# A change to a kernel

A Trainium2 kernel in raw Bass. Each change is traced through the code before it is run; then its result is given, and at the end why.

## The inputs

From the reference program:

~~~python
kernel_name = 'mk_flamingo_gated_d1_seqx_r2_279a30'
~~~

The reference program's inputs, by name, type and shape:

~~~text
x: float32 [8, 512, 512]
ctx_1024: float32 [8, 512, 512]
mask_SxS2_bk1: bool [512, 512]
g_xattn: float32 [1]
g_ffn: float32 [1]
L0_xattn_q_w: float32 [512, 512]
L0_xattn_q_b: float32 [512]
L0_xattn_k_w: float32 [512, 512]
L0_xattn_k_b: float32 [512]
L0_xattn_v_w: float32 [512, 512]
L0_xattn_v_b: float32 [512]
L0_xattn_o_w: float32 [512, 512]
L0_xattn_o_b: float32 [512]
L0_ffn_W_r: float32 [512, 512]
L0_ffn_W_k: float32 [512, 512]
L0_ffn_W_v: float32 [512, 512]
L0_ffn_mu_r: float32 [512]
L0_ffn_mu_k: float32 [512]
~~~

## The kernel

This version passes the check below. Parts that the changes do not touch are left out, as marked.

~~~python
from contextlib import ExitStack
import concourse.bass as bass
from concourse import mybir
F32 = mybir.dt.float32
F32R = mybir.dt.float32r
BF16 = mybir.dt.bfloat16
U8 = mybir.dt.uint8
I32 = mybir.dt.int32
ALU = mybir.AluOpType
ACT = mybir.ActivationFunctionType
P = 128
B, S, D = 8, 512, 512
NH, HD = 16, 32
CH = D // P
TT = S // P
GH = P // HD
GROUPS = NH // GH
TILES = GH * TT
EPS = 1e-5
SCALE = 1.0 / float(HD) ** 0.5
MASKED = 2.0 ** 100
RSQRT_MAGIC = float(0x5F3759DF)
NEWTON = 3
TERMS = 3
END = TILES + 1
def parts(kind, n, *steps):
    return {step: [(kind, n, part, len(steps))] for part, step in enumerate(steps)}
PE_SIDE = [
# ... lines 29 to 33 left out
def out_side(pe_side, lag):
    table = [{} for _ in range(GROUPS)]
    for c in range(GROUPS):
        for step, items in pe_side[c].items():
            for kind, n, part, of in items:
                if part == of - 1:
                    at = step + 1 + (lag if kind != "V" else 0)
                    table[c].setdefault(at if at < TILES else END, []).append((kind, n))
    return table
def prepare_at(nb):
    first, then = nb - 2, nb - 1
    if nb == 1:
        return {(0, 1, 15): ("xT", 2), (0, 2, 0): ("xT", 3)}
    return {(first, 3, 0): ("rows", 0), (first, 3, 2): ("rows", 1), (first, 3, 10): ("rows", 2),
            (first, 3, 12): ("rows", 3), (first, 3, 14): ("xT", 0), (then, 0, 3): ("xT", 1), (then, 0, 10): ("store", 0),
            (then, 0, 14): ("spread", 0), (then, 1, 10): ("xT", 2), (then, 1, 12): ("xT", 3)}
def stats_at(nb):
    return (None, None, (0, 0, 5), (0, 0, 9)) if nb == 1 else (
        (nb - 2, 3, 7), (nb - 2, 3, 9), (nb - 1, 0, 3), (nb - 1, 0, 5))
DIVIDE_STEP = 12
C_ITEMS, T_ITEMS = [("C", n) for n in range(CH)], [("T", n) for n in range(TT)]
PROLOGUE = C_ITEMS + T_ITEMS + [("K", 0), ("Q", 0), ("V", 0)]
SECOND = {(0, 0, 1): "K", (0, 0, 3): "Q"}
PE_SIDE_LAST = [PE_SIDE[0], PE_SIDE[1], parts("V", 3, *range(0, 6)), {}]
PE_SIDES = [PE_SIDE, PE_SIDE_LAST]
ORDER, ORDER_LAST = ([item for c in range(GROUPS) for item in
                      [i[:2] for step in range(END) for i in pe_side[c].get(step, []) if i[2] == 0] + [("R", c)]]
                     for pe_side in PE_SIDES)
ORDERS = [PROLOGUE] + [ORDER] * (B - 1) + [ORDER_LAST]
HI_SIDE, LO_SIDE = ([out_side(pe_side, lag) for pe_side in PE_SIDES] for lag in (0, 1))
S_BANKS, SIDE_BANKS = 3, 2
SM_RING, P_RING = 4, 4
AHEAD_S, AHEAD_P = 3, 2
HEAD = 1
DMA_HEAD = 16
BANDS = 3
UNIT = 256
UM = UNIT // P
LAST_SIDE = {
# ... lines 73 to 75 left out
LAST_RESIDUAL, LAST_STATS, LAST_NORM = ((2, 13), (2, END)), (2, END), (3, 3)
LAST_TURNED = ((3, 5), (3, 6))
LAST_DIFFERENCE, LAST_MIXED, LAST_SECOND_RESIDUAL = (3, 9), (3, 11), (3, 14)
LAST_BY_ACT = ((3, 4), (3, 10))
def build(nc, x, ctxT, mask, g_xattn, g_ffn, wq, bq, wk, bk, wv, bv, wo, bo, wr, wkk, wvv, mur, muk, ident_d, xT_d, out,
# ... lines 81 to 84 left out
    def sem(name):
        return keep.enter_context(nc.semaphore(name))
    def sb(stack, name, shape, dt=F32):
        return stack.enter_context(nc.sbuf_tensor(name, shape, dt))
    with keep:
        banks = [keep.enter_context(nc.psum_tensor(f"bank{i}", [P, 512], F32)) for i in range(8)]
# ... lines 91 to 133 left out
        def halves(name, *shape):
            return [sb(stage2, f"{name}{h}", [P, *shape]) for h in range(2)]
        def pair(name):
            return [sb(stage2, f"{name}_{part}", [P, CH, UNIT], F32R) for part in ("hi", "lo")]
# ... lines 138 to 177 left out
        x_ld, c_ld = [sem(f"x_ld{t}") for t in range(TT)], sem("c_ld")
        rows_ld, xT_ld = [sem("rows_ld0"), sem("rows_ld1")], [sem("xT_ld0"), sem("xT_ld1")]
        mr_copy, mr_st, mr_ld = sem("mr_copy"), sem("mr_st"), sem("mr_ld")
        x_mid, x_hat, x_hi, x_lo = sem("x_mid"), sem("x_hat"), sem("x_hi"), sem("x_lo")
        ct_hi, ct_lo = sem("ct_hi"), sem("ct_lo")
        bn_done, mv_done, root_chain, xhat_done = sem("bn_done"), sem("mv_done"), sem("root_chain"), sem("xhat_done")
        side_mm, side_hi, side_done = sem("side_mm"), sem("side_hi"), sem("side_done")
        part_st = [[sem(f"{n}_{part}_st") for part in ("hi", "lo")] for n in "qk"]
        stacked = [sem(f"{n}_stacked") for n in "qk"]
        copied = [[sem(f"{n}_copied_head{j}") for j in range(GH)] for n in "qk"]
        rows1_ld, rings_set, root_first = sem("rows1_ld"), sem("rings_set"), sem("root_first")
        second_mm, second_hi, second_lo = ([sem(f"{n}_second_{what}") for n in "qk"] for what in ("mm", "hi", "lo"))
        pv_mm = sem("pv_mm")
        s_mm, s_min, p_exp, p_tr = sem("s_mm"), sem("s_min"), sem("p_exp"), sem("p_tr")
        pt_out = [sem("pt_out_even"), sem("pt_out_odd")]
        rden_ready, rden_st, rden_ld, ctx_done = sem("rden_ready"), sem("rden_st"), sem("rden_ld"), sem("ctx_done")
        ctx_st = [sem("ctx_st0"), sem("ctx_st1")]
        w2_ld, w2r_ld = [sem("w2_ld0"), sem("w2_ld1")], sem("w2r_ld")
        o_last = [sem("o_last0"), sem("o_last1")]
        w2_hi_done, w2_lo_done = ([sem(f"w2_{what}_done{n}") for n in range(4)] for what in ("hi", "lo"))
        c2_ld, x2_ld = [sem("c2_ld0"), sem("c2_ld1")], [sem("x2_ld0"), sem("x2_ld1")]
        c2_hi, c2_lo, xb_done = sem("c2_hi"), sem("c2_lo"), sem("xb_done")
        o_mm, x1_done, bn2_done, mv2_done = sem("o_mm"), sem("x1_done"), sem("bn2_done"), sem("mv2_done")
        root_chain2, xh_done, t_mm, xT_done, carry_done = (
            sem("root_chain2"), sem("xh_done"), sem("t_mm"), sem("xT_done"), sem("carry_done"))
        diff_done, mix_done, mixhi_done, mixlo_done = sem("diff_done"), [sem("mixk"), sem("mixr")], [
            sem("mixk_hi"), sem("mixr_hi")], [sem("mixk_lo"), sem("mixr_lo")]
        k_mm, r_mm, v_mm = sem("k_mm"), sem("r_mm"), sem("v_mm")
        relu_done, kact_done, kacthi_done, kactlo_done, recept_done = (
            sem("relu_done"), sem("kact_done"), sem("kacthi_done"), sem("kactlo_done"), sem("recept_done"))
        y_done, o_done = sem("y_done"), sem("o_done")
        out_st = [sem("out_st0"), sem("out_st1")]
        def number(b, item, kinds):
            at = 0 if b is None else b + 1
            before = sum(len([i for i in order if i[0] in kinds]) for order in ORDERS[:at])
            return before + [i for i in ORDERS[at] if i[0] in kinds].index(item)
        def side_no(b, item):
            return number(b, item, "CTKQVR")
        def side_bank_of(b, item):
            if (b, item) == (None, ("V", 0)):
                return first_v_bank
            if item in T_ITEMS:
                return turn_bank[item[1]]
            if (b, item) == (B - 1, ("R", GROUPS - 1)):
                return r_bank[0]
            return side_bank[side_no(b, item) % SIDE_BANKS]
        o_bank = [side_bank_of(B - 1, item) for item in (("V", GROUPS - 1), ("R", GROUPS - 2))]
        def mm_no(b, item):
            return number(b, item, "TKQVR")
        def hi_no(b, item):
            return number(b, item, "CTKQ")
        def done(number):
            return number + 1 + SIDE_BANKS
        def listed(table, b, c, step):
            return table[is_last(b)][c].get(step, [])
        def is_last(b):
            return b == B - 1
        def column_parts(b, h, m):
            if is_last(b) and h == 1 and m == UM - 1:
                return slice(0, UNIT), slice(UNIT, D)
            return (slice(0, D),)
        def by_dve(b, c, i):
            return i % 2 == 0 and not (is_last(b) and (c, i) in LAST_BY_ACT)
        def tile_no(b, c, i):
            return b * (GROUPS * TILES) + (c * TILES + i)
        def where(c, i):
            c, i = c + i // TILES, i % TILES
            return c % 2, i // TT, i % TT
        def blocks(bank):
            return bank[:].rearrange("p (a t) -> p a t", a=TT)
        CHAIN, CHAIN_FIRST = 3 + 4 * NEWTON, 3 + 3 * NEWTON
        block = keep.enter_context(nc.Block())
        @block.sync
        def _(sp):
            def load_x(t):
                sp.dma_start(x_rows[:, t, :], x[bass.ds(t * P, P), :]).then_inc(x_ld[t], 16)
            def load_ctx(b):
                if b == 1:
                    sp.wait_ge(bn_done, 2 * TT)
                if b > 1:
                    sp.wait_ge(ct_lo, (b - 1) * CH)
                sp.dma_start(cT_raw[:], ctxT[bass.ds(b * D, D), :].rearrange("(a p) t -> p a t", p=P)).then_inc(c_ld, 16)
            def load_w(n, w):
                sp.dma_start(pT[:, n, :, :], w.rearrange("(a p) e -> p a e", p=P)).then_inc(w_ld[n], 16)
            for t in range(TT):
                load_x(t)
            sp.dma_start(ident[:], ident_d).then_inc(ident_ld, 16)
            load_w(1, wk)
            load_ctx(0)
            for t, a in ((bq_col, bq), (bk_col, bk)):
                sp.dma_start(t[:], a).then_inc(bias_ld, 16)
            load_w(0, wq)
            load_w(2, wv)
            sp.dma_start(mask_u8, mask.rearrange("(t p) k -> p t k", p=P)).then_inc(mask_ld, 16)
            sp.dma_start(bv_row[:], bv.to_broadcast([P, D])).then_inc(bv_ld, 16)
            for t, a in ((mur_col, mur), (muk_col, muk)):
                sp.dma_start(t[:], a).then_inc(small_ld, 16)
            sp.dma_start(gates[:, 0:1], g_xattn.to_broadcast([P, 1])).then_inc(small_ld, 16)
            sp.dma_start(gates[:, 1:2], g_ffn.to_broadcast([P, 1])).then_inc(small_ld, 16)
            sp.dma_start(tgbo[:], bo.to_broadcast([P, D])).then_inc(small_ld, 16)
            def copy_rows(which, j, bands, source):
                for band in bands:
                    sp.dma_start(stack[0][which][HD * band:HD * (band + 1), j, :].bitcast(F32),
                                 source[which][HD * j:HD * (j + 1), :].bitcast(F32)).then_inc(copied[which][j], 16)
            sp.wait_ge(side_done, done(side_no(None, ("C", CH - 1))))
            sp.dma_start(cT_raw[:], x[bass.ds(S, S), :].rearrange("(p t) c -> p t c", t=TT)).then_inc(rows1_ld, 16)
            sp.wait_ge(side_done, done(side_no(None, ("K", 0))))
            for j in range(GH):
                copy_rows(1, j, (0, 2), qk_hi)
                copy_rows(1, j, (1,), qk_lo)
            sp.wait_ge(side_done, done(side_no(None, ("Q", 0))))
            for j in range(2, GH):
                copy_rows(0, j, (0, 1), qk_hi)
                copy_rows(0, j, (2,), qk_lo)
            def store_second(kind):
                which = "QK".index(kind)
                sp.wait_ge(second_hi[which], 1)
                sp.dma_start(qk_dram[1, which, 0], qk_hi[which][:].bitcast(F32)).then_inc(part_st[which][0], 16)
                sp.wait_ge(second_lo[which], 1)
                sp.dma_start(qk_dram[1, which, 1], qk_lo[which][:].bitcast(F32)).then_inc(part_st[which][1], 16)
            def store(b, kind, n):
                which = "QK".index(kind)
                g = n if b is None else b * GROUPS + n
                sp.wait_ge(side_hi, hi_no(b, (kind, n)) + 1)
                sp.dma_start(qk_dram[g, which, 0], qk_hi[which][:].bitcast(F32)).then_inc(part_st[which][0], 16)
                sp.wait_ge(side_done, done(side_no(b, (kind, n))))
                sp.dma_start(qk_dram[g, which, 1], qk_lo[which][:].bitcast(F32)).then_inc(part_st[which][1], 16)
            def load_bands(g, kind):
                which = "QK".index(kind)
                sp.wait_ge(s_mm, (g - 1) * TILES + HEAD)
                for part in range(2):
                    sp.wait_ge(part_st[which][part], g * 16)
                    for band in range(BANDS):
                        if ((0, 0, 1), (0, 1, 0))[which][band] == part:
                            sp.dma_start(stack[g % 2][which][HD * band:HD * (band + 1), :, :].bitcast(F32),
                                         qk_dram[g, which, part].rearrange("(j d) t -> d j t", j=GH)).then_inc(
                                             stacked[which], 16)
            def load_turned(b, h):
                sp.dma_start(c_raw[h][:], ctx_dram[bass.ds(b * D, D), :].rearrange("(a p) t -> p a t", p=P)[
                    :, :, h * UNIT:(h + 1) * UNIT]).then_inc(c2_ld[h], 16)
            def load_rows(b, h):
                sp.dma_start(x_in[h][:], x[bass.ds(b * S + h * UNIT, UNIT), :].rearrange(
                    "(m p) c -> p m c", p=P)).then_inc(x2_ld[h], 16)
            W2 = (wo, wkk, wr, wvv)
            def load_w2r():
                sp.wait_ge(side_mm, mm_no(B - 1, ("V", 3)) + 1)
                sp.dma_start(w2r_raw[:], wr.rearrange("(a p) e -> p a e", p=P)).then_inc(w2r_ld, 16)
            def load_w2(n):
                if n == 3:
                    sp.wait_ge(w2_lo_done[0], 1)
                sp.dma_start(w2_raw[n % 3][:], W2[n].rearrange("(a p) e -> p a e", p=P)).then_inc(w2_ld[n % 3], 16)
            def load_first_xT(a):
                sp.wait_ge(side_done, done(side_no(None, ("T", TT - 1))))
                sp.dma_start(x_rows[:, 2 + a, :], xT_d[bass.ds(D + a * P, P), :]).then_inc(xT_ld[a], 16)
            def spread_first_rows():
                sp.wait_ge(mr_copy, 1)
                sp.wait_ge(root_chain, CHAIN)
                sp.dma_start(mr_dram[1].rearrange("(k p t) -> p k t", k=2, p=P), mean_rstd[:]).then_inc(mr_st, 16)
                sp.wait_ge(mr_st, 16)
                sp.dma_start(x_rows[:, 0:2, :].rearrange("p k t -> p (k t)"),
                             mr_dram[1:2, :].to_broadcast([P, 2 * S])).then_inc(mr_ld, 16)
            def store_context(b, c):
                sp.wait_ge(ctx_done, b * GROUPS + c + 1)
                sp.dma_start(ctx_dram[bass.ds(b * D + c * P, P), :], ctx_sb[:, c % 2, :]).then_inc(ctx_st[c % 2], 16)
            def store_rden(b, c):
                sp.wait_ge(side_done, done(side_no(b, ("R", c))))
                sp.dma_start(rden_dram[b * GROUPS + c].rearrange("(r q) -> r q", r=TILES),
                             rden_rows[c % 2]).then_inc(rden_st, 16)
            def spread_rden(g):
                sp.wait_ge(rden_st, (g + 1) * 16)
                sp.wait_ge(ctx_done, g)
                for j in range(GH):
                    sp.dma_start(rden_bc[j * HD:(j + 1) * HD, :],
                                 rden_dram[g:g + 1, j * S:(j + 1) * S].to_broadcast([HD, S])).then_inc(rden_ld, 16)
            def batch(b):
                more = not is_last(b)
                for c in range(GROUPS):
                    g = b * GROUPS + c
                    previous = (b, c - 1) if c else (b - 1, GROUPS - 1)
                    if c == 0 and b:
                        store(b - 1, "Q", 5)
                    if c == 1:
                        store(b, "Q", 2)
                    if c == 3 and more:
                        store(b, "K", 4)
                    if g:
                        store_rden(*previous)
                    if c == 0 and b == 0:
                        store_second("K")
                        load_bands(1, "K")
                        store_second("Q")
                        load_bands(1, "Q")
                    elif c < 3:
                        load_bands(g + 1, "K")
                        load_bands(g + 1, "Q")
                    elif more:
                        load_bands(g + 1, "Q")
                        load_bands(g + 1, "K")
                    if g:
                        spread_rden(g - 1)
                    if c == 0:
                        store(b, "K", 2)
                    if c == 1:
                        store(b, "Q", 3)
                    if c == 1 and not more:
                        load_turned(0, 0)
                        load_turned(0, 1)
                        load_w2(3)
                    if c == 2 and not more:
                        load_w2r()
                    if g:
                        store_context(*previous)
                    if c == 0 and more:
                        load_ctx(b + 1)
                    if c == 0 and b == 0:
                        for a in range(2):
                            load_first_xT(a)
                        spread_first_rows()
                    if c == 1:
                        store(b, "K", 3)
                    if c == 2 and more:
                        store(b, "Q", 4)
                    if c == 3 and more:
                        store(b, "K", 5)
                    if c == 0 and not more:
                        sp.wait_ge(x_lo, (B - 1) * CH)
                        sp.wait_ge(ct_lo, (B - 1) * CH)
                        load_w2(0)
                        load_w2(1)
                    if c == 1 and not more:
                        for which in range(2):
                            for part in range(2):
                                sp.wait_ge(part_st[which][part], (B * GROUPS - 1) * 16)
                        load_rows(0, 0)
                        load_rows(0, 1)
            for b in range(B):
                batch(b)
            sp.wait_ge(ctx_st[0], 16 * 2 * B + DMA_HEAD)
            sp.wait_ge(ctx_st[1], 16 * (2 * B - 1) + DMA_HEAD)
            store_rden(B - 1, GROUPS - 1)
            spread_rden(B * GROUPS - 1)
            def load_unit(u):
                b, h = u // 2, u % 2
                sp.wait_ge(c2_lo, u - 1)
                sp.wait_ge(x1_done, (u - 1) * UM)
                if is_last(b):
                    sp.wait_ge(ctx_st[1], 16 * 2 * B + DMA_HEAD)
                load_turned(b, h)
                load_rows(b, h)
            load_unit(2)
            def step2(b, h):
                u = b * 2 + h
                if u + 3 < 2 * B:
                    load_unit(u + 3)
                if b + h == 0:
                    store_context(B - 1, GROUPS - 1)
                if h and is_last(b):
                    for m in range(UM):
                        for part, cols in enumerate(column_parts(b, h, m)):
                            sp.wait_ge(o_last[m], part + 1)
                            sp.dma_start(out[bass.ds(b * S + h * UNIT + m * P, P), cols], o_sb[:, h, m, cols]).then_inc(
                                out_st[h], 16)
                    return
                sp.wait_ge(o_done, b * 2 + h + 1 + HEAD)
                sp.dma_start(out[bass.ds(b * S + h * UNIT, UNIT), :].rearrange("(m p) c -> p m c", p=P),
                             o_sb[:, h]).then_inc(out_st[h], 16)
            for b in range(B):
                step2(b, 0)
                step2(b, 1)
            sp.wait_ge(out_st[0], 16 * B + DMA_HEAD)
            sp.wait_ge(out_st[1], 16 * (B - 1 + UM + 1) + DMA_HEAD)
        @block.tensor
        def _(pe):
            def three_terms(dst, w_hi, w_lo, r_hi, r_lo, lhs, rhs, last=2, late=None):
                terms = [(w_hi, r_lo), (w_lo, r_hi), (w_hi, r_hi)]
                terms.append(terms.pop(last))
                for part, (left, right) in enumerate(terms):
                    if late and part == TERMS - 1:
                        late()
                    for a in range(CH):
                        mm = nc.tensor.matmul(dst, lhs(left, a), rhs(right, a), start=(part == 0 and a == 0),
                                              stop=(part == TERMS - 1 and a == CH - 1))
                return mm
            def share(total, part, of):
                return range(total * part // of, total * (part + 1) // of)
            def side(b, kind, n, part, of):
                item = (kind, n)
                bank = side_bank_of(b, item)
                if kind == "C":
                    return
                if part == 0 and kind != "T":
                    pe.wait_ge(side_done, side_no(b, item) + 1)
                if part == 0 and (b, kind, n) == (0, "V", 1):
                    pe.wait_ge(second_lo[0], 1)
                if (kind, n) == ("Q", 4):
                    pe.wait_ge(x_lo, b * CH + (share(CH * TERMS, part, of)[-1]) // TERMS + 1)
                if (kind, n) == ("K", 4):
                    pe.wait_ge(ct_lo, b * CH + (share(CH * TERMS, part, of)[-1]) // TERMS + 1)
                if kind == "T":
                    pe.wait_ge(xhat_done, n + 1)
                    for a in range(CH):
                        mm = nc.tensor.transpose(bank[:, a * P:(a + 1) * P], x_rows[:, n, a * P:(a + 1) * P], ident[:])
                if kind in "QK":
                    which = "QK".index(kind)
                    cols = slice((n % 4) * P, (n % 4 + 1) * P)
                    w_hi, w_lo, r_hi, r_lo = w1_hi[which], w1_lo[which], act_hi[which], act_lo[which]
                    for at in share(TERMS * CH, part, of):
                        left, right = ((w_hi, r_lo), (w_lo, r_hi), (w_hi, r_hi))[at % TERMS]
                        mm = nc.tensor.matmul(bank[:], left[:, at // TERMS, cols], right[:, at // TERMS, :],
                                              start=(at == 0), stop=(at == TERMS * CH - 1))
                if kind == "V":
                    for at in share(2 * TERMS * CH, part, of):
                        k, term, a = at // (TERMS * CH), at // CH % TERMS, at % CH
                        keys = 2 * (n % 2) + k
                        left, right = ((act_hi[1], w1_lo[2]), (act_lo[1], w1_hi[2]), (act_hi[1], w1_hi[2]))[term]
                        mm = nc.tensor.matmul(bank[:, k * UNIT:(k + 1) * UNIT], left[:, a, keys * P:(keys + 1) * P],
                                              right[:, a, n // 2 * UNIT:(n // 2 + 1) * UNIT],
                                              start=(term == 0 and a == 0), stop=(term == TERMS - 1 and a == CH - 1))
                if kind == "R":
                    if is_last(b) and n == GROUPS - 2:
                        pe.wait_ge(x1_done, 1)
                    pe.wait_ge(rden_ready, b * GROUPS + n + 1 + HEAD)
                    mm = nc.tensor.transpose(bank[0:TILES, 0:P], rden[:], ident[:])
                if part == of - 1:
                    mm.then_inc(side_mm, 1)
            def scores(b, c, i):
                slot, j, q = where(c, i)
                g = b * GROUPS + c + i // TILES
                if g == 0 and i % TT == 0:
                    for heads in copied:
                        pe.wait_ge(heads[j], BANDS * 16)
                if g and i % TILES == 0:
                    for bands in stacked:
                        pe.wait_ge(bands, g * BANDS * 16)
                pe.wait_ge(s_min, tile_no(b, c, i) + 1)
                nc.tensor.matmul(s_bank[tile_no(b, c, i) % S_BANKS][:], stack[slot][0][:, j, q * P:(q + 1) * P],
                                 stack[slot][1][:, j, :], start=True, stop=True).then_inc(s_mm, 1)
            def transpose_probs(b, c, i):
                pe.wait_ge(p_exp, tile_no(b, c, i) + 1 + SM_RING)
                if (b, c, i) == (0, 0, 1):
                    pe.wait_ge(side_done, done(side_no(None, ("V", 0))))
                pe.wait_ge(pt_out[i % 2], b * (GROUPS * TILES // 2) + (c * TILES + i) // 2 + HEAD)
                for a in range(TT):
                    mm = nc.tensor.transpose(pt_bank[i % 2][:, a * P:(a + 1) * P],
                                             probs[:, i % P_RING, a * P:(a + 1) * P], ident[:])
                mm.then_inc(p_tr, 1)
            def context(b, c):
                for s in range(2):
                    pe.wait_ge(pt_out[s], (b * GROUPS + c + 1) * (TILES // 2) + HEAD)
                pe.wait_ge(ctx_done, b * GROUPS + c)
                for a in range(TT):
                    for j in range(GH):
                        head = c * GH + j
                        mm = nc.tensor.matmul(pv_bank[j * HD:(j + 1) * HD, :], v_sb[:, a, head * HD:(head + 1) * HD],
                                              pT[:, j, a, :], start=(a == 0), stop=(a == TT - 1))
                mm.then_inc(pv_mm, 1)
            pe.wait_ge(ident_ld, 16)
            def product(which, n, bank, w, act_part, start=False, stop=False, ready=None):
                for a in range(CH):
                    if ready:
                        ready(a)
                    mm = nc.tensor.matmul(bank[:], w[which][:, a, n * P:(n + 1) * P], act_part[which][:, a, :],
                                          start=start and a == 0, stop=stop and a == CH - 1)
                return mm
            def first_values(keys):
                for act_part, w in ((act_hi, w1_hi), (act_lo, w1_hi), (act_hi, w1_lo)):
                    if w is w1_lo:
                        pe.wait_ge(w_lo_done, 3)
                    for a in range(CH):
                        mm = nc.tensor.matmul(first_v_bank[:, keys * UNIT:(keys + 1) * UNIT],
                                              act_part[1][:, a, keys * P:(keys + 1) * P], w[2][:, a, 0:UNIT],
                                              start=act_part is act_hi and w is w1_hi and a == 0,
                                              stop=w is w1_lo and a == CH - 1)
                return mm
            def chunk_rounded(a):
                pe.wait_ge(side_hi, hi_no(None, ("C", a)) + 1)
            def chunk_split(a):
                pe.wait_ge(side_done, done(side_no(None, ("C", a))))
            for t in range(TT):
                side(None, "T", t, 0, 1)
            k_first, q_first = side_bank_of(None, ("K", 0)), side_bank_of(None, ("Q", 0))
            pe.wait_ge(w_hi_done, 1)
            product(1, 0, k_first, w1_hi, act_hi, start=True, ready=chunk_rounded)
            pe.wait_ge(w_lo_done, 1)
            product(1, 0, k_first, w1_lo, act_hi)
            product(1, 0, k_first, w1_hi, act_lo, stop=True, ready=chunk_split).then_inc(side_mm, 1)
            product(1, 1, second_bank[1], w1_hi, act_hi, start=True)
            product(1, 1, second_bank[1], w1_lo, act_hi)
            product(1, 1, second_bank[1], w1_hi, act_lo, stop=True).then_inc(second_mm[1], 1)
            pe.wait_ge(w_hi_done, 2)
            pe.wait_ge(side_hi, hi_no(None, ("T", TT - 1)) + 1)
            product(0, 0, q_first, w1_hi, act_hi, start=True)
            pe.wait_ge(side_done, done(side_no(None, ("T", TT - 1))))
            product(0, 0, q_first, w1_hi, act_lo)
            pe.wait_ge(side_done, done(side_no(None, ("K", 0))))
            product(0, 1, second_bank[0], w1_hi, act_hi, start=True)
            pe.wait_ge(w_lo_done, 2)
            product(0, 0, q_first, w1_lo, act_hi, stop=True).then_inc(side_mm, 1)
            product(0, 1, second_bank[0], w1_hi, act_lo)
            product(0, 1, second_bank[0], w1_lo, act_hi, stop=True).then_inc(second_mm[0], 1)
            pe.wait_ge(w_hi_done, 3)
            first_values(0)
            for i in range(AHEAD_S):
                scores(0, 0, i)
            first_values(1).then_inc(side_mm, 1)
            scores(0, 0, AHEAD_S)
            def batch(b):
                for c in range(GROUPS):
                    for i in range(TILES):
                        if i and not (is_last(b) and c == GROUPS - 1 and i + AHEAD_S >= TILES):
                            scores(b, c, i + AHEAD_S)
                        for item in listed(PE_SIDES, b, c, i):
                            side(b, *item)
                        if is_last(b):
                            first_unit(c, i)
                        transpose_probs(b, c, i)
                    for item in listed(PE_SIDES, b, c, TILES):
                        side(b, *item)
# ... lines 596 to 601 left out
            def first_unit(c, i):
                for kind, n, part, of in LAST_SIDE.get(c, {}).get(i, []):
                    if kind == "X":
                        first_turned(n)
                    if kind == "O":
                        first_o_proj(n // UM, n % UM, part, of)
            def first_turned(m):
                if m == 0:
                    pe.wait_ge(x1_done, UM)
                if m == 1:
                    pe.wait_ge(side_done, done(side_no(B - 1, ("R", GROUPS - 2))))
                pe.wait_ge(xh_done, m + 1)
                for a in range(CH):
                    mm = nc.tensor.transpose(o_bank[m][:, a * P:(a + 1) * P], xh[:, m, a * P:(a + 1) * P], ident[:])
                mm.then_inc(t_mm, 1)
# ... lines 617 to 635 left out
            def transposes(b, h):
                u = b * 2 + h
                pe.wait_ge(kact_done, u * UM + HEAD)
                for m in range(UM):
                    pe.wait_ge(xh_done, u * UM + m + 1)
                    for a in range(CH):
                        mm = nc.tensor.transpose(k_bank[m][:, a * P:(a + 1) * P], xh[:, m, a * P:(a + 1) * P], ident[:])
                    mm.then_inc(t_mm, 1)
            for b in range(B):
                batch(b)
            def o_proj(b, h):
                u = b * 2 + h
                pe.wait_ge(c2_lo, u + 1)
                pe.wait_ge(x1_done, u * UM)
                for m in range(UM):
                    three_terms(o_bank[m][:], c_hi, c_lo, w2_hi[0], w2_lo[0],
                                lambda w, a: w[:, a, m * P:(m + 1) * P], lambda r, a: r[:, a, :]).then_inc(o_mm, 1)
# ... lines 653 to 665 left out
            def r_proj(b, h):
                u = b * 2 + h
                pe.wait_ge(w2_lo_done[2], 1)
                pe.wait_ge(mixhi_done[1], u + 1)
                pe.wait_ge(recept_done, u * UM + HEAD)
                if u == 0:
                    pe.wait_ge(side_done, done(side_no(B - 1, ("R", GROUPS - 1))))
                for m in range(UM):
                    three_terms(r_bank[m][:], mix_hi[1], mix_lo[1], w2_hi[2], w2_lo[2],
                                lambda w, a: w[:, a, m * P:(m + 1) * P], lambda r, a: r[:, a, :], last=1,
                                late=lambda: pe.wait_ge(mixlo_done[1], u + 1)).then_inc(r_mm, 1)
            def v_proj(b, h):
                u = b * 2 + h
                pe.wait_ge(w2_lo_done[3], 1)
                pe.wait_ge(kacthi_done, u + 1)
                pe.wait_ge(y_done, u * UM + HEAD)
                for m in range(UM):
                    for part, cols in enumerate(column_parts(b, h, m)):
                        three_terms((v_bank[m], o_bank[0])[part][:, cols], kact_hi, kact_lo, w2_hi[3], w2_lo[3],
                                    lambda w, a: w[:, a, m * P:(m + 1) * P], lambda r, a: r[:, a, cols], last=1,
                                    late=lambda: pe.wait_ge(kactlo_done, u + 1 + HEAD)).then_inc(v_mm, 1)
            def step2(b, h):
                k_proj(b, h)
                r_proj(b, h)
                if h == 0:
                    transposes(b, 1)
                elif not is_last(b):
                    transposes(b + 1, 0)
                v_proj(b, h)
                if not is_last(b):
                    o_proj(b + 1, h)
# ... lines 697 to 700 left out
        def _(act):
            def split_w(n):
                act.wait_ge(w_ld[n], 16)
                nc.scalar.mul(w1_hi[n][:], pT[:, n], -SCALE if n == 0 else 1.0).then_inc(w_hi_done, 1)
# ... lines 705 to 725 left out
            def second(kind):
                which = "QK".index(kind)
                act.wait_ge(second_mm[which], 1)
                for heads in copied[which]:
                    act.wait_ge(heads, BANDS * 16)
                nc.scalar.activation(qk_hi[which][:], second_bank[which][:], ACT.Identity,
                                     bias=(bq_neg, bk_col)[which][:, 1:2]).then_inc(second_hi[which], 1)
            def copy_queries(j):
                for band, source in enumerate((qk_hi, qk_hi, qk_lo)):
                    if j == 0 and band == 2:
                        act.wait_ge(side_done, done(side_no(None, ("Q", 0))))
                    act.dma_start(stack[0][0][HD * band:HD * (band + 1), j, :].bitcast(F32),
                                  source[0][HD * j:HD * (j + 1), :].bitcast(F32)).then_inc(copied[0][j], 16)
            def load_rows(b, t):
                act.wait_ge(x_lo, (b - 1) * CH)
                if t >= 2:
                    act.wait_ge(bn_done, b * TT + t - 1)
                act.dma_start(x_rows[:, t % 2, :],
                              x[bass.ds(b * S, S), :].rearrange("(p t) c -> t p c", t=TT)[t]).then_inc(rows_ld[t % 2], 16)
            def load_xT(b, a):
                act.wait_ge(x_lo, (b - 1) * CH + (a - 1 if a >= 2 else 0))
                act.dma_start(x_rows[:, 2 + a % 2, :], xT_d[bass.ds(b * D + a * P, P), :]).then_inc(xT_ld[a % 2], 16)
            def store_mean_rstd(b):
                act.wait_ge(mr_copy, b)
                act.wait_ge(root_chain, b * CHAIN)
                act.dma_start(mr_dram[b].rearrange("(k p t) -> p k t", k=2, p=P), mean_rstd[:]).then_inc(mr_st, 16)
            def spread_mean_rstd(b):
                act.wait_ge(mr_st, b * 16)
                act.dma_start(x_rows[:, 0:2, :].rearrange("p k t -> p (k t)"),
                              mr_dram[b:b + 1, :].to_broadcast([P, 2 * S])).then_inc(mr_ld, 16)
            def prepare(b, c, i):
                for nb in (b + 1, b + 2):
                    if nb < B and (b, c, i) in prepare_at(nb):
                        what, n = prepare_at(nb)[b, c, i]
                        if what == "rows":
                            load_rows(nb, n)
                        if what == "xT":
                            load_xT(nb, n)
                        if what == "store":
                            store_mean_rstd(nb)
                        if what == "spread":
                            spread_mean_rstd(nb)
            def exp(b, c, i):
                if i == TILES and b * GROUPS + c:
                    act.wait_ge(rden_ready, b * GROUPS + c + HEAD)
                act.wait_ge(s_min, tile_no(b, c, i) + 1 + S_BANKS)
                act.wait_ge(p_tr, tile_no(b, c, i) + 1)
                g = (c + i // TILES) % 2
                k = i % TILES
                nc.scalar.activation(probs[:, i % P_RING, :], neg_s[:, i % SM_RING, :], ACT.Exp,
                                     bias=negmax[:, k:k + 1], scale=-1.0,
                                     accum_out=den[:, g, k:k + 1]).then_inc(p_exp, 1)
            def probs_out(b, c, i):
                _, j, q = where(c, i)
                act.wait_ge(p_tr, tile_no(b, c, i) + 1 + P_RING)
                nc.scalar.copy(pT[:, j, :, q * P:(q + 1) * P], blocks(pt_bank[i % 2])).then_inc(pt_out[i % 2], 1)
# ... lines 782 to 798 left out
            def tile_step(b, c, i):
                if not (is_last(b) and c == GROUPS - 1 and i + AHEAD_P >= TILES):
                    exp(b, c, i + AHEAD_P)
                if (b, c, i) in SECOND:
                    second(SECOND[b, c, i])
                for kind, n in listed(HI_SIDE, b, c, i):
                    side(b, kind, n)
                if not by_dve(b, c, i):
                    probs_out(b, c, i)
            def batch(b):
                for c in range(GROUPS):
                    for i in range(TILES):
                        tile_step(b, c, i)
                        prepare(b, c, i)
                        if is_last(b) and (c, i) in LAST_TURNED:
                            first_turned(LAST_TURNED.index((c, i)))
                    for kind, n in listed(HI_SIDE, b, c, END):
                        side(b, kind, n)
            def first_turned(m):
                act.wait_ge(t_mm, m + 1)
                nc.scalar.copy(xT[0][:, :, 1 + m * P:1 + (m + 1) * P], blocks(o_bank[m])).then_inc(xT_done, 1)
            def context_hi(b, h):
                act.wait_ge(c2_ld[h], b * 16 + 16)
                act.wait_ge(o_mm, (b * 2 + h) * UM)
                nc.scalar.copy(c_hi[:], c_raw[h][:]).then_inc(c2_hi, 1)
            for b in range(B):
                batch(b)
            def xT_out(b, h):
                u = b * 2 + h
                if h == 1:
                    act.wait_ge(xT_done, u * UM)
                    nc.scalar.copy(xT[1][:, :, 0:1], xT[0][:, :, UNIT:UNIT + 1]).then_inc(carry_done, 1)
                for m in range(UM):
                    act.wait_ge(t_mm, u * UM + m + 1)
                    nc.scalar.copy(xT[h][:, :, 1 + m * P:1 + (m + 1) * P], blocks(k_bank[m])).then_inc(xT_done, 1)
            def mixed_hi(b, h, n):
                act.wait_ge(mix_done[n], (b * 2 + h + 1) * CH)
                nc.scalar.copy(mix_hi[n][:], mix[n][:]).then_inc(mixhi_done[n], 1)
# ... lines 837 to 864 left out
            def split_w(n):
                dve.wait_ge(w_hi_done, 1 + (1, 0, 2).index(n))
                nc.vector.scalar_tensor_tensor(out=w1_lo[n][:], in0=pT[:, n], scalar=-SCALE if n == 0 else 1.0,
                                               in1=w1_hi[n][:], op0=ALU.mult, op1=ALU.subtract).then_inc(w_lo_done, 1)
            def row_stats(b, t):
                if b == 0:
                    dve.wait_ge(x_ld[t], 16)
                    rows = x_rows[:, t, :]
                elif b == 1:
                    dve.wait_ge(rows1_ld, 16)
                    rows = cT_raw[:, t, :]
                else:
                    dve.wait_ge(rows_ld[t % 2], ((b - 2) * 2 + t // 2 + 1) * 16)
                    rows = x_rows[:, t % 2, :]
                dve.wait_ge(mv_done, b * TT)
                nc.vector.bn_stats(stats[:, t, :], rows).then_inc(bn_done, 1)
            def mean_and_variance(b):
                if b:
                    if b > 1:
                        dve.wait_ge(root_chain, (b - 1) * CHAIN)
                    dve.wait_ge(mr_copy, b - 1)
                for t in range(TT):
                    dve.wait_ge(bn_done, b * TT + t + 1)
                    nc.vector.bn_aggr(mv[:, t, :], stats[:, t, :]).then_inc(mv_done, 1)
# ... lines 889 to 916 left out
            def divide(b, c):
                g = b * GROUPS + c
                dve.wait_ge(rden_ld, (g + 1) * GH * 16)
                dve.wait_ge(pv_mm, g + 1)
                nc.vector.tensor_tensor(ctx_sb[:, c % 2, :], pv_bank[:], rden_bc[:], ALU.mult).then_inc(ctx_done, 1)
            def mask_and_min(b, c, i):
                _, _, q = where(c, i)
                k = i % TILES
                dve.wait_ge(s_mm, tile_no(b, c, i) + 1 + HEAD)
                dve.wait_ge(p_exp, tile_no(b, c, i) + 1)
                nc.vector.tensor_tensor_reduce(neg_s[:, i % SM_RING, :], s_bank[tile_no(b, c, i) % S_BANKS][:], mask_big[:, q, :], 1.0,
                                               3e38, ALU.add, ALU.min, negmax[:, k:k + 1]).then_inc(s_min, 1)
            def probs_out(b, c, i):
                _, j, q = where(c, i)
                dve.wait_ge(p_tr, tile_no(b, c, i) + 1 + P_RING)
                nc.vector.tensor_copy(pT[:, j, :, q * P:(q + 1) * P], blocks(pt_bank[i % 2])).then_inc(pt_out[0], 1)
            def reciprocals(b, c):
                g = b * GROUPS + c
                dve.wait_ge(p_exp, (g + 1) * TILES + SM_RING)
                nc.vector.reciprocal(rden[:], den[:, c % 2, :]).then_inc(rden_ready, 1)
            def second(kind):
                which = "QK".index(kind)
                dve.wait_ge(second_hi[which], 1)
                nc.vector.scalar_tensor_tensor(out=qk_lo[which][:], in0=second_bank[which][:],
                                               scalar=(bq_neg, bk_col)[which][:, 1:2], in1=qk_hi[which][:],
                                               op0=ALU.add, op1=ALU.subtract).then_inc(second_lo[which], 1)
            def inverse_root_first():
                n = [0]
                def link(ins):
                    n[0] += 1
                    ins.then_inc(root_first, 1)
                    dve.wait_ge(root_first, n[0])
# ... lines 949 to 985 left out
            def gate_bias():
                dve.wait_ge(consts, 2)
                nc.vector.tensor_scalar(tgbo[:], tgbo[:], tg[:, 0:1], None, ALU.mult).then_inc(consts, 1)
            def tile_step(b, c, i):
                if not (is_last(b) and c == GROUPS - 1 and i + AHEAD_S >= TILES):
                    mask_and_min(b, c, i + AHEAD_S)
                if (b, c, i) in SECOND:
                    second(SECOND[b, c, i])
                for kind, n in listed(LO_SIDE, b, c, i):
                    side(b, kind, n)
                if by_dve(b, c, i):
                    probs_out(b, c, i)
# ... lines 998 to 1020 left out
            def context_lo(b, h):
                dve.wait_ge(c2_hi, b * 2 + h + 1)
                nc.vector.tensor_tensor(c_lo[:], c_raw[h][:], c_hi[:], ALU.subtract).then_inc(c2_lo, 1)
# ... lines 1024 to 1044 left out
            def residual(b, h, m, bank):
                dve.wait_ge(o_mm, (b * 2 + h) * UM + m + 1)
                nc.vector.scalar_tensor_tensor(out=x1[h][:, m], in0=bank[:], scalar=tg[:, 0:1],
                                               in1=x_in[h][:, m], op0=ALU.mult, op1=ALU.add).then_inc(x1_done, 1)
            def residual_stats(b, h):
                u = b * 2 + h
                dve.wait_ge(mv2_done, u * UM)
                dve.wait_ge(xh_done, u * UM)
                for m in range(UM):
                    dve.wait_ge(x1_done, u * UM + m + 1)
                    nc.vector.bn_stats(stats2[:, m, :], x1[h][:, m]).then_inc(bn2_done, 1)
                for m in range(UM):
                    dve.wait_ge(bn2_done, u * UM + m + 1)
                    nc.vector.bn_aggr(mv2[:, m, :], stats2[:, m, :]).then_inc(mv2_done, 1)
            def residual1(b, h):
                u = b * 2 + h
                dve.wait_ge(xb_done, u + 1)
                dve.wait_ge(o_done, u - 1 + HEAD)
                for m in range(UM):
                    residual(b, h, m, o_bank[m])
                residual_stats(b, h)
            def normalise2(b, h):
                u = b * 2 + h
                dve.wait_ge(root_chain2, (u + 1) * CHAIN)
                dve.wait_ge(t_mm, u * UM)
                for m in range(UM):
                    nc.vector.tensor_scalar(xh[:, m], x1[h][:, m], mv2[:, m, 0:1], rstd2[:, m:m + 1],
                                            ALU.subtract, ALU.mult).then_inc(xh_done, 1)
            def difference(b, h):
                u = b * 2 + h
                dve.wait_ge(xT_done, (u + 1) * UM)
                if h == 1:
                    dve.wait_ge(carry_done, b + 1)
                dve.wait_ge(mix_done[1], u * CH)
                nc.vector.tensor_tensor(diff[:], xT[h][:, :, 1:1 + UNIT], xT[h][:, :, 0:UNIT],
                                        ALU.subtract).then_inc(diff_done, 1)
                dve.wait_ge(diff_done, u + 1)
            def mixed(b, h, n):
                dve.wait_ge(mixlo_done[n], b * 2 + h)
                for a in range(CH):
                    nc.vector.scalar_tensor_tensor(out=mix[n][:, a], in0=diff[:, a],
                                                   scalar=(muk_col, mur_col)[n][:, a:a + 1],
                                                   in1=xT[h][:, a, 0:UNIT], op0=ALU.mult,
                                                   op1=ALU.add).then_inc(mix_done[n], 1)
            def mixed_lo(b, h, n):
                dve.wait_ge(mixhi_done[n], b * 2 + h + 1)
                nc.vector.tensor_tensor(mix_lo[n][:], mix[n][:], mix_hi[n][:], ALU.subtract).then_inc(mixlo_done[n], 1)
# ... lines 1092 to 1150 left out
                def link(ins):
                    n[0] += 1
                    ins.then_inc(sem_, 1)
                    pool.wait_ge(sem_, base + n[0])
# ... lines 1155 to 1162 left out
            def rstd_of(b):
                pool.wait_ge(mv_done, (b + 1) * TT)
                pool.wait_ge(root_first, CHAIN_FIRST)
                pool.wait_ge(mr_st, (b - 1) * 16)
                nc.gpsimd.tensor_copy(mean_rstd[:, 0, :], mv[:, :, 0]).then_inc(mr_copy, 1)
                inverse_root((b - 1) * CHAIN, root_chain, mv[:, :, 1], var_eps[:], mean_rstd[:, 1, :], newton[:])
            def centre(b, a):
                pool.wait_ge(xT_ld[a % 2], ((b - 1) * 2 + a // 2 + 1) * 16)
                pool.wait_ge(mr_ld, b * 16)
                nc.gpsimd.tensor_tensor(x_rows[:, 2 + a % 2, :], x_rows[:, 2 + a % 2, :], x_rows[:, 0, :],
                                        ALU.subtract).then_inc(x_mid, 1)
            def scale_rows(b, a):
                pool.wait_ge(x_mid, (b - 1) * CH + a + 1)
                nc.gpsimd.tensor_tensor(x_rows[:, 2 + a % 2, :], x_rows[:, 2 + a % 2, :], x_rows[:, 1, :],
                                        ALU.mult).then_inc(x_hat, 1)
            def x_rounded(b, a):
                pool.wait_ge(x_hat, (b - 1) * CH + a + 1)
                pool.wait_ge(side_mm, mm_no(b - 1, ("Q", GROUPS - 1)) + 1)
                nc.gpsimd.tensor_copy(act_hi[0][:, a, :], x_rows[:, 2 + a % 2, :]).then_inc(x_hi, 1)
            def x_rest(b, a):
                pool.wait_ge(x_hi, (b - 1) * CH + a + 1)
                nc.gpsimd.tensor_tensor(act_lo[0][:, a, :], x_rows[:, 2 + a % 2, :], act_hi[0][:, a, :],
                                        ALU.subtract).then_inc(x_lo, 1)
            def c_rounded(b, a):
                pool.wait_ge(c_ld, b * 16 + 16)
                pool.wait_ge(side_mm, mm_no(b - 1, ("V", 3)) + 1)
                nc.gpsimd.tensor_copy(act_hi[1][:, a, :], cT_raw[:, a, :]).then_inc(ct_hi, 1)
            def c_rest(b, a):
                pool.wait_ge(ct_hi, (b - 1) * CH + a + 1)
                nc.gpsimd.tensor_tensor(act_lo[1][:, a, :], cT_raw[:, a, :], act_hi[1][:, a, :],
                                        ALU.subtract).then_inc(ct_lo, 1)
# ... lines 1194 to 1209 left out
            def add_bias(b, h):
                pool.wait_ge(x2_ld[h], b * 16 + 16)
                nc.gpsimd.tensor_tensor(x_in[h][:], x_in[h][:], tgbo[:, None, :].to_broadcast([P, UM, D]),
                                        ALU.add).then_inc(xb_done, 1)
            def inverse_root2(b, h):
                u = b * 2 + h
                pool.wait_ge(mv2_done, (u + 1) * UM)
                inverse_root(u * CHAIN, root_chain2, mv2[:, :, 1], var_eps2[:], rstd2[:], newton2[:])
            def step2(b, h):
                u = b * 2 + h
                if h and is_last(b):
                    return
                if u == 0:
                    inverse_root2(0, 1)
                if not is_last(b):
                    add_bias(b + 1, h)
                if u:
                    inverse_root2(*((b, 1) if h == 0 else (b + 1, 0)))
                pool.wait_ge(y_done, (u + 1) * UM + HEAD)
                nc.gpsimd.tensor_tensor(o_sb[:, h], o_sb[:, h], x1[h], ALU.add).then_inc(o_done, 1)
# ... lines 1230 to 1242 left out
            def first_context(h):
                pool.wait_ge(c2_ld[h], 16)
                pool.wait_ge(o_mm, h * UM)
                nc.gpsimd.tensor_copy(c_hi[:], c_raw[h][:]).then_inc(c2_hi, 1)
                pool.wait_ge(c2_hi, h + 1)
                for a in (0, 2):
                    ins = nc.gpsimd.tensor_tensor(c_lo[:, a:a + 2, :], c_raw[h][:, a:a + 2, :], c_hi[:, a:a + 2, :], ALU.subtract)
                ins.then_inc(c2_lo, 1)
            def first_bias(h):
                pool.wait_ge(x2_ld[h], 16)
                for m in range(UM):
                    ins = nc.gpsimd.tensor_tensor(x_in[h][:, m], x_in[h][:, m], tgbo[:], ALU.add)
                ins.then_inc(xb_done, 1)
# ... lines 1256 to 1270 left out
def kernel(x, ctx_1024, mask_SxS2_bk1, g_xattn, g_ffn, L0_xattn_q_w, L0_xattn_q_b, L0_xattn_k_w, L0_xattn_k_b,
# ... lines 1272 to 1276 left out
    def turned(w):
        return np.ascontiguousarray(np.asarray(w).T)
    def columns(v):
        return np.ascontiguousarray(np.asarray(v).reshape(CH, P).T)
    def row(v):
        return np.asarray(v).reshape(1, -1)
# ... lines 1283 to 1297 left out
    args = [nc.dram_tensor(name, a.shape, mybir.dt.from_np(a.dtype), kind="ExternalInput").ap()
            for name, a in arrays.items()]
    out = nc.dram_tensor("out", (B * S, D), F32, kind="ExternalOutput").ap()
    ctx_dram = nc.dram_tensor("ctx_dram", (B * D, S), F32, kind="Internal").ap()
    qk_dram = nc.dram_tensor("qk_dram", (B * GROUPS, 2, 2, P, S), F32, kind="Internal").ap()
    mr_dram = nc.dram_tensor("mr_dram", (B, 2 * S), F32, kind="Internal").ap()
    rden_dram = nc.dram_tensor("rden_dram", (B * GROUPS, TILES * P), F32, kind="Internal").ap()
# ... lines 1305 to 1308 left out
~~~

## The check

Each version is built for the chip and then run in the instruction-level simulator with its race detector on. The run must end, and the outputs must be finite and agree with the reference within bounds. A version can fail by a data race, a semaphore race, a deadlock, NaN or inf, wrong values, a read of memory that it has not written, or a refusal by the build. The simulator fills memory that was never written with NaN and refuses most reads of bytes that still belong to an earlier tile. The race detector takes semaphore waits and drains, with what follows from them, as order. Queue order serves between TensorE's matmuls and transposes, except in the row-tile case below; on another engine it does not order a compute instruction's write after an earlier compute instruction's read, whatever the distance. It also counts as data races, when nothing orders them, two engines on one PSUM bank and 32-partition quadrant, reads included; two matmuls from different row tiles of one tiling mode into one bank and quadrant; and two Pool instructions in which different Q7 cores both read or both write the same 16 partitions, the cores being counted from each operand's start partition. A wait on an engine's compute instruction covers its earlier compute instructions. Most reads of SBUF or PSUM bytes last written under another tensor's name are refused, padding included.

## Change 1, to the kernel above

~~~diff
--- before.py
+++ after.py
@@ -375,8 +375,14 @@
                         load_bands(g + 1, "K")
                     if g:
                         spread_rden(g - 1)
+                    if c == 0 and b == 0:
+                        sp.wait_ge(stacked[0], BANDS * 16)
                     if c == 0:
                         store(b, "K", 2)
+                    if c == 0 and b == 0:
+                        for a in range(2):
+                            load_first_xT(a)
+                        spread_first_rows()
                     if c == 1:
                         store(b, "Q", 3)
                     if c == 1 and not more:
@@ -389,10 +395,6 @@
                         store_context(*previous)
                     if c == 0 and more:
                         load_ctx(b + 1)
-                    if c == 0 and b == 0:
-                        for a in range(2):
-                            load_first_xT(a)
-                        spread_first_rows()
                     if c == 1:
                         store(b, "K", 3)
                     if c == 2 and more:
~~~

### Trace

1. Hunks, in diff order.
 - Hunk 1a adds, at b=0 c=0 on SP, `sp.wait_ge(stacked[0], BANDS * 16)`, a wait for 48 on the Q-band semaphore, before `store(b, "K", 2)`.
 - Hunk 1b puts `load_first_xT(0)`, `load_first_xT(1)` and `spread_first_rows()` directly after that store. They touch x_rows slots 0 to 3, mr_dram[1], xT_ld, mr_st and mr_ld.
 - Hunk 2 deletes the same block from after `load_ctx(b + 1)`. The net effect is that `load_ctx(1)` (cT_raw, c_ld) now follows the block.

2. Can the new wait be met, and by exactly one set of increments? "QK".index("Q") is 0, so `stacked[0]` is raised only by `load_bands(·, "Q")`. For g=1 that issues three band DMAs: part 0 goes to bands 0 and 2 under (0, 1, 0), part 1 to band 1. That makes 3 × 16 = 48. The call stands just ahead on the same queue. The next `load_bands(2, "Q")` is issued by SP in c=1, after the wait, so nothing else can fill the count. 48 means all three landed. PE waits for the same number: `g * BANDS * 16` with g=1.

3. Does that wait hang? Its DMAs need `s_mm >= 0 * 16 + HEAD` and part_st[0][0], part_st[0][1] at 16, which come from `store_second("Q")`. SP already blocked on `second_hi[0]` and `second_lo[0]` there. Both come from tile step (0,0,3). Once issued, the DMAs complete without further waiting. So the wait adds only DMA latency, and no engine's progress is needed beyond what SP had already consumed.

4. What order did the moved block lose? Formerly `load_ctx(1)` stood before it with `sp.wait_ge(bn_done, 2 * TT)`, that is 8. The question is whether an x_rows access was ordered only by this. For `load_first_xT(a)` the write goes to slots 2 and 3. Earlier users there are bn_stats of b=0 (rows t=2,3), the normalisation that raises xhat_done, and the PE transposes T2 and T3. The call has its own wait, `done(side_no(None, ("T", TT - 1)))`; T3 is number 7, so 7+1+2 = 10. The T3 side output follows side_mm from PE, whose wait covers its earlier transposes, and those follow xhat_done. The b=1 statistics read `cT_raw[:, t, :]`, not x_rows. The lost bn_done value therefore guards cT_raw, not these slots.

5. `spread_first_rows()`: reads mean_rstd after `mr_copy >= 1` and `root_chain >= CHAIN` (15), then stores to mr_dram[1]. It waits `mr_st >= 16` before reading mr_dram[1] back, the full count the Trainium skill's DMA page asks of a dependent DMA. The write goes to slots 0 and 1, last read by T0 and T1, which the T3 wait covers. Pool's rstd_of(1) waits `mv_done >= 8`, which lies after all eight bn_stats, so bn_done 8 is implied here anyway.

6. `load_ctx(1)` now: does it still protect cT_raw? It keeps `bn_done >= 8`, covering the last bn_stats of the rows1 data; the C-chunk readers were covered before the rows1 load by `("C", CH - 1)`. Being later only strengthens the order.

7. Does delaying c_ld make a cycle? A cycle would need Pool to wait on c_ld for batch 1 before finishing rstd_of(1). The consumer is c_rounded(1, a), which also waits for V3 of batch 0 through side_mm. Pool's batch order and PE_SIDE are left out. In the old text, SP's spread already preceded load_bands(2), store_rden and spread_rden of c=1, so a Pool order putting c_rounded(1) first would need V3 before those loads. DVE's bn_stats at (0,0,5) and (0,0,9) wait on rows1_ld, not c_ld. The printed lines show no wait on c_ld feeding root_chain, mr_copy or side_hi of K2.

8. Neighbours: `store(0, "K", 2)` waits side_hi and side_done for K2 as before, and writes qk_dram[2,1]. Later part_st waits use 2 × 16, unchanged. ACT's first `load_xT(1, 2)` at (0,1,15) waits `x_lo >= 1`, which follows Pool's reading of slot 2 loaded here under xT_ld[0], so the semaphore's two increments stay ordered.

9. Weighing: no fault was met. The riskiest access is the DMA into x_rows slots 2 and 3, now without the bn_done wait ahead of it; `sp.wait_ge(side_done, done(side_no(None, ("T", TT - 1))))` closes it. The residual doubt is Pool's unseen order. The forecast is that the version passes.

Verdict before the run: it passes the check (chance of passing: 95 in 100).

### Result

The version passed the check. It also gave the right result on a Trainium2 chip.

## Why change 1 passed

A near version deadlocked:

~~~text
DeadlockException: Deadlock detected!
simulate(): machine quiescent with 6 timeline(s) still parked — deadlock:
  Core 0: SP waits for an instruction of its own.
  Core 0: SP is stuck at I-113 (EventSemaphore, just before kernel.py:302): q_stacked (Sem141) is 48 and must be >= 96. SP I-142 (DMACopy, kernel.py:312) would add 16, but comes 17 instructions after this wait, on the same engine; 89 more instructions would add to it.
  Core 0: ACT is stuck at I-10354 (EventSemaphore, just before kernel.py:727): q_hi_st (Sem137) is 16 and must be >= 32. SP I-129 (DMACopy, kernel.py:302) would add 16, but comes 9 instructions after I-113, where SP is stuck; 29 more instructions would add to it.
[cut]
~~~

From that version to this one:

~~~diff
--- before.py
+++ after.py
@@ -377,5 +377,5 @@
                         spread_rden(g - 1)
                     if c == 0 and b == 0:
-                        sp.wait_ge(stacked[0], 2 * BANDS * 16)
+                        sp.wait_ge(stacked[0], BANDS * 16)
                     if c == 0:
                         store(b, "K", 2)
~~~

The added wait is the easiest place to break: SP waits on a semaphore that its own queue raises, so the DMAs that make up the count must be issued before the wait. `load_bands(1, "Q")`, called earlier in c=0, issues `BANDS` = 3 DMAs, each `.then_inc(stacked[which], 16)`, so 48. The wait asks for `BANDS * 16` = 48. These DMAs depend only on `s_mm` >= 1 and part_st[0] at 16, on which SP had already waited.

The near version asks for `2 * BANDS * 16` = 96. The message shows q_stacked at 48, needing 96, and the next +16 from SP I-142, 17 instructions behind the stuck I-113. That is likely the first DMA of `load_bands(2, "Q")` in c=1, behind the wait. ACT stalls in turn on q_hi_st: 16 of 32, the rest coming from I-129 behind I-113.

The deciding rule, from the code and the message: increments issued later on the same queue cannot meet a wait ahead of them.

The moved block keeps its own guards: `done(side_no(None, ("T", TT - 1)))` = 10 for x_rows, and `mr_copy`, `root_chain` and `mr_st` for the spread. `load_ctx(1)` keeps `bn_done` >= 8.

The trace in hindsight. Step 2 decided it: the DMAs that raise 48 are issued before the wait, and the next Q bands only in c=1. The near version's message confirms that.

Step 2 has one false detail: "part 0 goes to bands 0 and 2 under (0, 1, 0), part 1 to band 1". For Q, `which` is 0, so the tuple is (0, 0, 1): part 0 fills bands 0 and 1, part 1 fills band 2. The total stays 3 × 16 = 48.

Step 7 rests partly on the left-out Pool batch order and PE_SIDE; it said so. The pass settles its doubt, that a later `load_ctx(1)` might close a cycle, for the simulator; the chip run gave the right result as well.

To carry over. When a wait is added on a queue for a semaphore that this queue's own DMAs raise, add up the increments issued before the wait and compare them with the threshold; anything issued after it cannot help.
